# A change to a kernel

A Trainium2 kernel in raw Bass. Each change is traced through the code before it is run; then its result is given, and at the end why.

## The inputs

From the reference program:

~~~python
kernel_name = 'mk_gps_d2_gnn_r8_c6ac77'
~~~

The reference program's inputs, by name, type and shape:

~~~text
x: float32 [1250, 1024]
src: int32 [20000]
dst: int32 [20000]
edge_weight: float32 [20000]
L0_gnn_qmask: float32 [50, 60, 2]
L0_gnn_W1: float32 [1024, 512]
L0_gnn_b1: float32 [512]
L0_gnn_gate_w: float32 [4, 1024, 1]
L0_gnn_gate_b: float32 [4, 1]
L0_mix_Wq: float32 [1024, 1024]
L0_mix_bq: float32 [1024]
L0_mix_Wk: float32 [1024, 1024]
L0_mix_bk: float32 [1024]
L0_mix_Wv: float32 [1024, 1024]
L0_mix_bv: float32 [1024]
L0_mix_Wo: float32 [1024, 1024]
L0_mix_bo: float32 [1024]
L0_ffn_gate: float32 [1024, 8]
L0_ffn_experts_w1: float32 [8, 1024, 512]
L0_ffn_experts_w2: float32 [8, 512, 1024]
L0_ffn_experts_w3: float32 [8, 1024, 512]
L1_gnn_bias: float32 [1024]
L1_mix_q_w: float32 [1024, 1024]
L1_mix_q_b: float32 [1024]
L1_mix_k_w: float32 [1024, 1024]
L1_mix_k_b: float32 [1024]
L1_mix_v_w: float32 [1024, 1024]
L1_mix_v_b: float32 [1024]
L1_mix_o_w: float32 [1024, 1024]
L1_mix_o_b: float32 [1024]
L1_ffn_w_gate: int32 [384, 1024]
L1_ffn_w_up: int32 [384, 1024]
L1_ffn_w_down: int32 [1024, 384]
~~~

## The kernel

This version passes the check below. Parts that the changes do not touch are left out, as marked.

~~~python
from contextlib import contextmanager, ExitStack
import math
import numpy as np
import concourse.bass as bass
from concourse import mybir
F32, F32R, I32, U32, U16, BF16 = (mybir.dt.float32, mybir.dt.float32r, mybir.dt.int32, mybir.dt.uint32,
                                  mybir.dt.uint16, mybir.dt.bfloat16)
ALU = mybir.AluOpType
ACT = mybir.ActivationFunctionType
AX = mybir.AxisListType
P = 128
N = 1250
E = 20000
D = 1024
NH = 512
# ... lines 16 to 25 left out
EP, EK = 125, 160
# ... lines 27 to 38 left out
        self.sem = sem
# ... lines 40 to 110 left out
class Weights:
    def __init__(self, raw, kept, scale=None):
        self.raw, self.hi, self.lo, self.scale = raw, kept[:, 0], kept[:, 1], scale
    def make_hi(self, e, slot):
        return e.activation(self.hi[:, slot], self.raw[:, slot], ACT.Copy, scale=self.scale or 1.0)
# ... lines 116 to 123 left out
class Query:
    def __init__(self, raw, place):
        self.raw, self.hi, self.lo = raw[:, 0], *place
    def make_hi(self, e):
        return e.activation(self.hi, self.raw, ACT.Copy)
    def make_lo(self, e):
        return e.tensor_tensor(self.lo, self.raw, self.hi.bitcast(F32), ALU.subtract)
    def begin(self, e, ps, xh, xl):
        cut = lambda w: [w[:, k * P:(k + 1) * P] for k in range(KC)]
        return product(e, ps[:, 3, 0:width(0)], (cut(self.hi), cut(self.lo)), parts(xh, xl, 0))
# ... lines 134 to 143 left out
def tile(t):
    return slice(CUTS[t], CUTS[t + 1])
def width(t):
    return CUTS[t + 1] - CUTS[t]
# ... lines 148 to 167 left out
class Norm:
# ... lines 169 to 176 left out
    def moments_of(self, e, x, c):
# ... lines 178 to 185 left out
        e.reciprocal(self.at(self.rv, c), self.at(self.ve, c)).then_inc(self.inverse.sem)
# ... lines 187 to 199 left out
class Resident:
    signals = {}
    def __init__(self, p, units, width, raw, slots, ahead, kept, made=0, more=None, lent=()):
        there = kept.shape[2] * D // width
        extra = units - there - len(lent)
        own = p.sb("w", [P, 2, extra, width], F32R) if extra else None
        old = [kept[:, h].rearrange("p s (h n) -> p (s h) n", n=width) for h in range(2)]
        homes = [[old[h][:, u] for u in range(there)] + [l[h] for l in lent] + [own[:, h, u] for u in range(extra)]
# ... lines 208 to 224 left out
    def make_high(self, e, u):
        s = u % self.slots
        e.wait_ge(*self.loaded[u])
        e.activation(self.hi[u], self.raw[:, s], ACT.Copy).then_inc(self.high.sem)
# ... lines 229 to 238 left out
def sort_and_embed(nc, rest, xh, xl, x_dram, w_dram, bias_dram, x1, res, dram, idx, pay, spill, raw, then, xa, kept, ps, room, place, lent, xb):
    RING, PB, HR, LR, QC, TR, SHIFT = 4, 12, 3, 4, 16, 4, 17
# ... lines 241 to 247 left out
    with Phase(nc, "em", wall=False) as p:
# ... lines 249 to 254 left out
        ld, consts = p.raises("ld", ["bias"], 16), p.raises("consts", ["one", "ident"])
# ... lines 256 to 280 left out
        x1s, bias = room.take([P, 2, NH], F32), sb("bias", [P, NH])
# ... lines 282 to 289 left out
        own, lent = sb("loc", [EP + 1, LR - 1, PB, EK], BF16), lent[0:EP + 1].bitcast(BF16)
        loc = lambda i: own[:, i % LR] if i % LR < LR - 1 else lent.rearrange("p (b k) -> p b k", b=PB)
# ... lines 292 to 306 left out
        py, pg = [ps[:, 4 + b] for b in range(2)], two_banks(ps, 6)
# ... lines 308 to 314 left out
        def _(e):
# ... lines 316 to 333 left out
            e.dma_start(bias[:], bias_dram.broadcast_to([P, NH])).then_inc(ld.sem, 16)
# ... lines 335 to 397 left out
        def _(e):
# ... lines 399 to 438 left out
            for c in C:
# ... lines 440 to 443 left out
                for k in U:
# ... lines 445 to 450 left out
                    elif c == TC - 1 and k % 2:
# ... lines 452 to 481 left out
        def _(e):
            def split(c):
                r = rows_of(c)
                e.wait_ge(*turned[c])
                e.activation(xh[:, :, tokens(c)], px[c % 2][:, :, 0:r], ACT.Copy).then_inc(high.sem)
            def take(m):
# ... lines 488 to 492 left out
                e.activation(flat(loc(i)[:, 3 * j:3 * j + 3]), pg[0:EP + 1, 0:3 * EK], ACT.Copy).then_inc(local.sem)
            n.root(e, 0)
            n.root(e, 1)
            for u in U:
                w.make_high(e, u)
                if u == 1:
                    split(0)
                    e.wait_ge(*keys_in_rows["key"])
                    e.activation(key_t[:, 0], pg[:, 0:EP], ACT.Copy).then_inc(key_turned.sem)
                    e.activation(key_t[0:EK - P, 1], pg[0:EK - P, P:P + EP], ACT.Copy).then_inc(key_turned.sem)
# ... lines 503 to 517 left out
        def _(e):
# ... lines 519 to 577 left out
            e.wait_ge(*ld["bias"])
            for c in C:
# ... lines 580 to 662 left out
                e.tensor_tensor(x1_of(c)[0:r], py[b][0:r], bias[0:r], ALU.add).then_inc(evicted.sem)
# ... lines 664 to 692 left out
def project(nc, rest, tag, at, xh, xl, w_dram, base, out, raw, first, more, at_stored, base_stored, then, then_scale, xr, kept, ps, ar):
    SLOTS, MADE, BEGUN = 4, 4, 4
    with Phase(nc, tag, wall=False) as p:
# ... lines 696 to 712 left out
        py = [two_banks(ps, 4 + 2 * b) for b in range(2)]
# ... lines 714 to 746 left out
        def _(e):
# ... lines 748 to 776 left out
            for t in range(2):
                e.wait_ge(*low[(CUTS[t + 1] - 1) // P])
                product(e, ps[:, 4 + t, 0:width(t)], up.blocks(0, 0, KC), parts(xh, xl, t)).then_inc(begun.sem)
# ... lines 780 to 782 left out
            product(e, ps[:, 0, 0:width(0)], up.blocks(1, 0, KC), parts(xh, xl, 0)).then_inc(begun.sem)
        @block.scalar
        def _(e):
            def split_at(c):
                e.wait_ge(*at_in[c % 2][c])
                e.activation(xh[:, :, tokens(c)], ar[:, c % 2, :, 0:rows_of(c)], ACT.Copy).then_inc(at_high.sem)
            def split(c):
# ... lines 790 to 792 left out
                e.activation(xh[:, :, tokens(c)], px[c % 2][:, :, 0:r], ACT.Copy).then_inc(high.sem)
# ... lines 794 to 843 left out
def project_and_count(nc, rest, tag, at, w_dram, bias_dram, res, dram, c16, first, more, at_stored, xr, halves, ps, ox, ar0):
    SLOTS, MADE, HB, HOT, PAIR = 4, 4, TC // 2, 3, 2
    UN = HB * HOME
    with Phase(nc, tag, wall=False) as p:
# ... lines 848 to 856 left out
        s_in, b_in, consts = p.raises("s_in", ["slots"], 16), p.raises("b_in", ["bias"], 16), p.raises("consts", ["iota"])
# ... lines 858 to 867 left out
        ar, bias = [ar0, p.sb("ar", [P, KC, P])[:]], p.sb("bias", [P, D])
# ... lines 869 to 877 left out
        py = [two_banks(ps, b) for b in (2, 0)]
# ... lines 879 to 891 left out
        def _(e):
# ... lines 893 to 904 left out
            e.dma_start(bias[:], bias_dram.broadcast_to([P, D])).then_inc(b_in.sem, 16)
# ... lines 906 to 978 left out
        def _(e):
            def split_at(c):
# ... lines 981 to 984 left out
                e.activation(xh[c % 2][:, :, 0:r], ar[c % 2][:, :, 0:r], ACT.Copy).then_inc(at_high.sem)
            def make_real(g):
# ... lines 987 to 990 left out
                e.activation(hr[:, n % PAIR], hd[:, turn[g] % HOT, :, 0:TP], ACT.Copy).then_inc(cast.sem)
            def scale(g, from_, to):
                n = kept[g]
                for u in range(from_, to):
                    c = slot(g) + u
                    a = e.activation(ws[:, n % PAIR, u, 0], hs[:, turn[g] % HOT, u, 0:TP], ACT.Copy,
# ... lines 997 to 999 left out
            def note(sub):
# ... lines 1001 to 1003 left out
                e.activation(c16[0:TP, h * HB + f:h * HB + f + nb, nodes(i)], pc[nth[sub] % 2][0:TP, 0:nb, 0:TP],
                             ACT.Copy).then_inc(noted.sem)
            w.make_high(e, 4)
            e.wait_ge(*s_in["slots"])
            for t, field in ((s4, 0), (d4, 1)):
                e.activation(t[:], slots[:, :, field].unsqueeze(2).broadcast_to([P, NST, 4]), ACT.Copy).then_inc(fours.sem)
# ... lines 1010 to 1029 left out
        def _(e):
# ... lines 1031 to 1066 left out
            def rebase(c):
                t = xr[0:rows_of(c), c % 3]
                e.wait_ge(*x_in[c % 3][c])
                e.tensor_tensor(t, t, bias[0:rows_of(c)], ALU.add).then_inc(based.sem)
# ... lines 1071 to 1088 left out
            e.wait_ge(*b_in["bias"])
# ... lines 1090 to 1112 left out
def graph_overflow(nc, dram, c16, spill):
# ... lines 1114 to 1116 left out
    with Phase(nc, "gb") as p:
# ... lines 1118 to 1122 left out
        spare, here = p.sem("spare"), p.sem("here")
# ... lines 1124 to 1144 left out
        def turn(e, sem, value):
            e.wait_ge(sem, value)
            e.sem_inc(spare, 1)
# ... lines 1148 to 1168 left out
        def _(e):
            with some(e):
                meet(e)
                e.wait_ge(*split["wlo"])
                with e.Fori(0, TURNS) as i:
                    for h in range(2):
                        turn(e, done[h], i + 1)
                        turn(e, source[h], i + 1)
                        for u in range(UN):
                            c = i * BODY + (h * UN + u)
                            e.activation(wh[:, h, u], hs[:, h, u].bitcast(F32), ACT.Copy,
                                         scale=whi[:, bass.ds(c, 1)].bitcast(F32))
                            a = e.activation(wl[:, h, u], hs[:, h, u].bitcast(F32), ACT.Copy,
# ... lines 1182 to 1195 left out
                        turn(e, scaled[h], i + 1)
                        for u in range(UN):
                            o = pw[2 * h + u // 4][0:TP, u % 4]
                            e.matmul(o, hd[:, h, u, 0:TP], wh[:, h, u], start=True, stop=False)
                            m = e.matmul(o, hd[:, h, u, 0:TP], wl[:, h, u], start=False, stop=True)
                        m.then_inc(done[h])
        @block.vector
        def _(e):
            with some(e):
                meet(e)
                for h in range(2):
                    e.sem_inc(added[h], 1)
                e.wait_ge(*ld["offw"])
                e.tensor_copy(whi[:], slots[:, :, 2])
                e.drain()
                e.tensor_tensor(wlo[:], slots[:, :, 2], whi[:].bitcast(F32), ALU.subtract).then_inc(split.sem)
                e.wait_ge(*consts["zero"])
                e.tensor_copy(cacc[:, 0:NBUCK * TP], counted)
                def hot(i, h):
                    for field, out, sem in ((0, hs, source[h]), (1, hd, target[h])):
                        t = slots[:, bass.ds(i * BODY + h * UN, UN), field]
                        e.tensor_tensor(out[:, h], t.unsqueeze(2).broadcast_to([P, UN, P]),
                                        iot[:].unsqueeze(1).broadcast_to([P, UN, P]), ALU.is_equal).then_inc(sem)
                with e.Fori(0, TURNS) as i:
                    for h in range(2):
                        turn(e, done[h], i + 1)
                        hot(i, h)
                    for h in range(2):
                        turn(e, done[h], i + 2)
                        for u in range(UN):
                            c = i * BODY + (h * UN + u)
                            oc = e.value_load(offc[0:1, bass.ds(c, 1)], min_val=0, max_val=NBUCK * TP)
                            ow = e.value_load(offw[0:1, bass.ds(c, 1)], min_val=0, max_val=WB * WB * TP)
                            a, b = cacc[:, bass.ds(oc, TP)], wacc[:, bass.ds(ow, TP)]
                            e.tensor_tensor(a, a, pc[2 * h + u // 4][0:TP, u % 4, 0:TP], ALU.add)
                            i_ = e.tensor_tensor(b, b, pw[2 * h + u // 4][0:TP, u % 4, 0:TP], ALU.add)
                            if u < UN - 1:
                                e.drain()
                        i_.then_inc(added[h])
                        e.drain()
                e.tensor_copy(counted, cacc[:, 0:NBUCK * TP]).then_inc(counts.sem)
def attention(nc, rest, tag, xh, xl, at, w_dram, bq_dram, bkv_dram, softly, raw, first, then, xr, xr_free, kept, ps, begun, place, onto, slots_free, freed, settled, beside=None, taken=(), room=None):
    PAIRS, SLOTS, RING = KC, 4, 3
    W2, KW, KP = 2 * P, 2 * P + 2, 2 * P + 16
    K, V, Q = 0, 1, 2
    MADE = range(4)
    with Phase(nc, tag) as p:
        p.take(*first.loaded, *taken, *freed, begun, settled)
        J, C, T = range(PAIRS // 2), range(TC), range(NT)
        A, B = PAIRS - 2, PAIRS - 1
        made = [(0, K), (0, V), (1, K), (1, V), (1, Q)]
        for j in J[1:]:
            a, b = 2 * j, 2 * j + 1
            made += [(a, K), (a, V), (b, K), (a, Q), (b, V), (b, Q)]
        line = [(0, Q)] + made
        nth = {u: n for n, u in enumerate(line)}
        chunks = [(j, c) for j in J for c in C]
        tiles = [(q, t) for q in range(PAIRS) for t in T]
        outs = tiles[:-2 * NT] + [(A, 0), (A, 1), (B, 0), (A, 2), (B, 1), (B, 2)]
        chunk_nth, tile_nth, out_nth = ({u: n for n, u in enumerate(o)} for o in (chunks, tiles, outs))
        ld, consts = p.raises("ld", ["bq"], 16), p.raises("consts", [("mask", 0), ("mask", 1), "kv"])
        bld = p.raises("bld", J, 16)
        loaded = [p.raises(f"loaded{s}", line[SLOTS + s::SLOTS], 16) for s in range(SLOTS)]
        arrived = lambda u: first.loaded[nth[u]][u[0] * 3 + u[1]] if nth[u] < SLOTS else loaded[nth[u] % SLOTS][u]
        high, low = p.raises("high", made), p.raises("low", made)
        q_done, at_done = p.raises("q_done", tiles[1:]), p.raises("at_done", tiles)
        q_raw, q_exp, q_map, q_high, q_low = (p.raises(n, tiles) for n in ("q_raw", "q_exp", "q_map", "q_high", "q_low"))
        kv_done, m_used = p.raises("kv_done", chunks), p.raises("m_used", chunks)
        kv_raw, kv_exp, kv_map = (p.raises(n, chunks) for n in ("kv_raw", "kv_exp", "kv_map"))
        kv_high, kv_low = p.raises("kv_high", chunks), p.raises("kv_low", chunks)
        m_raw, m_high, m_low = (p.raises(n, J) for n in ("m_raw", "m_high", "m_low"))
        den_raw, at_out = p.raises("den_raw", outs), p.raises("at_out", outs)
        stored = [p.raises(f"stored{t}", range(PAIRS), 16) for t in T]
        kv_mapped = kv_map if softly else kv_raw
        own = lambda n, shape: room.take(shape, F32) if room else p.sb(n, shape)[:]
        bq, nbq = p.sb("bq", [P, KC]), p.sb("nbq", [P, KC])
        bkv, mask = own("bkv", [P, 2 * W2]), own("mask", [P, P])
        kvf, neg = own("kvf", [P, RING, 2 * W2]), own("neg", [P, RING, W2])
        kv = p.sb("kv", [P, 2, RING, 2, KP], F32R)
        qf, qn = own("qf", [P, TM]), own("qn", [P, TM])
# ... lines 1276 to 1282 stand in the diff
        wh, wl = kept[:, 0], kept[:, 1]
        ar, oh, ol, out_bank = onto
        pairs_in, at_high, at_low = p.raises("pairs_in", ["pairs"], 16), *(
            p.raises(n, ["pairs", "six", "last"]) for n in ("at_high", "at_low"))
        o_high, o_low = p.raises("o_high", MADE), p.raises("o_low", MADE)
        ahead, more = Ahead(p, raw, MADE), Ahead(p, raw, range(4, KC), "more")
        out = Weights(raw, kept)
        part = slice(0, A)
        MW = W2 if softly else P
        assert width(2) * 2 <= 512
        block = p.block()
        def num_den(q, t):
            if t == 2:
                b = bank[0 if q % 2 == 0 else 1 if q == B else 7]
                return b[:, 0:width(t)], b[:, width(t):2 * width(t)]
            n, d = ((7, 6), (4 if softly else 6, 5))[t]
            return bank[n][:, 0:width(t)], bank[d][:, 0:width(t)]
        def kv_slot(u):
            return 2 * (u[0] % 2) + u[1]
        def held(w, u):
            return place[w] if u[1] == Q else kept[:, w, kv_slot(u)]
        @block.sync
        def _(e):
            def load(u):
                n = nth[u]
                if n > SLOTS:
                    e.wait_ge(*low[line[n - SLOTS]])
                e.dma_start(raw[:, n % SLOTS], w_dram[u[0] * 3 + u[1]]).then_inc(loaded[n % SLOTS].sem, 16)
            def load_bias(j):
                e.dma_start(bkv[:], bkv_dram[j:j + 1].broadcast_to([P, 2 * W2])).then_inc(bld.sem, 16)
            def store(q, t):
                e.wait_ge(*at_out[q, t])
                e.dma_start(at[q, :, tile(t)], ats[:, tile(t)]).then_inc(stored[t].sem, 16)
            load((1, V))
            e.dma_start(bq[:], bq_dram, allow_slow_non_contiguous=True).then_inc(ld.sem, 16)
            load_bias(0)
            load((1, Q))
            for j in J:
                a, b = 2 * j, 2 * j + 1
                for t in T if j else ():
                    store(a - 1, t)
                if j < J[-1]:
                    for u in ((a + 2, K), (a + 2, V), (b + 2, K), (a + 2, Q)):
                        load(u)
                    e.wait_ge(*kv_raw[j, TC - 1])
                    load_bias(j + 1)
                    for u in ((b + 2, V), (b + 2, Q)):
                        load(u)
                    for t in T:
                        store(a, t)
            for s in MADE:
                e.wait_ge(*low[line[len(line) - SLOTS + s]])
                ahead.load(e, then, s)
            e.wait_ge(*stored[0][A - 1])
            e.dma_start(ar[:, part], at[part, :, tokens(0)].rearrange("k p n -> p k n")).then_inc(pairs_in.sem, 16)
            for s in MADE:
                e.wait_ge(*o_low[s])
                more.load(e, then, s)
            store(A, 0)
            store(A, 1)
            store(B, 0)
            store(A, 2)
            store(B, 1)
            store(B, 2)
        @block.gpsimd
        def _(e):
            e.wait_ge(*settled.last())
            for a in range(2):
                for b in range(2):
                    i = e.memset(mask[64 * a:64 * a + 64, 64 * b:64 * b + 64], 1.0 if a == b else 0.0)
                i.then_inc(consts.sem)
                e.wait_ge(*consts["mask", a])
# ... lines 1355 to 1360 stand in the diff
                beside(e, p)
        @block.tensor
        def _(e):
            def query(q, t):
                n = tile_nth[q, t]
                if n >= 2:
                    e.wait_ge(*q_raw[tiles[n - 2]])
                if t == 0:
                    e.wait_ge(*high[q, Q])
                cut = lambda k: slice(k * P, (k + 1) * P)
                o = q_bank(q, t)
                for k in range(KC):
                    e.matmul(o, place[0][:, cut(k)], xl[:, k, tile(t)], start=k == 0, stop=False)
                for k in range(KC):
                    e.matmul(o, place[0][:, cut(k)], xh[:, k, tile(t)], start=False, stop=False)
                if t == 0:
                    e.wait_ge(*low[q, Q])
                for k in range(KC):
                    m = e.matmul(o, place[1][:, cut(k)], xh[:, k, tile(t)], start=False, stop=k == KC - 1)
                m.then_inc(q_done.sem)
            def keys(j, c):
                n, o = chunk_nth[j, c], bank[c % 2][0:rows_of(c)]
                if n >= 2:
                    e.wait_ge(*kv_raw[chunks[n - 2]])
                if c == 0:
                    if j:
                        e.wait_ge(*at_out[2 * j - 2, 2])
                    e.wait_ge(*high[2 * j + 1, V])
                cut = lambda w, k: w[:, :, k * P:(k + 1) * P]
                for k in range(KC):
                    e.matmul(o, xl[:, k, tokens(c)], cut(wh, k), start=k == 0, stop=False)
                for k in range(KC):
                    e.matmul(o, xh[:, k, tokens(c)], cut(wh, k), start=False, stop=False)
                if c == 0:
                    e.wait_ge(*low[2 * j + 1, V])
                for k in range(KC):
                    m = e.matmul(o, xh[:, k, tokens(c)], cut(wl, k), start=False, stop=k == KC - 1)
                m.then_inc(kv_done.sem)
            def gather(j, c):
                r, s = rows_of(c), chunk_nth[j, c] % RING
                if c == 0:
                    e.wait_ge(*consts["kv"])
                    if j and softly:
                        e.wait_ge(*at_out[2 * j - 1, 1])
                e.wait_ge(*kv_low[j, c])
                for q in range(2):
                    o = bank[4 + q][:, 0:2 * (KW - P)] if softly else bank[4 + q][:, 0:W2]
                    for h in (1, 0):
                        m = e.matmul(o, kv[0:r, h, s, q, 0:P], kv[0:r, :, s, q, P:KW if softly else W2],
                                     start=c == 0 and h == 1, stop=c == TC - 1 and h == 0)
                m.then_inc(m_used.sem)
            def attend(q, t):
                n = tile_nth[q, t]
                e.wait_ge(*m_low[q // 2])
                e.wait_ge(*q_low[q, t])
                if t == 0 and q % 2 == 0 and q:
                    e.wait_ge(*at_out[q - 1, 2])
                elif t < 2 and q % 2:
                    e.wait_ge(*at_out[q - 1, t])
                elif t == 1 and q and not softly:
                    e.wait_ge(*at_out[q - 1, 1])
                elif t == 2 and q % 2 and q < B:
                    e.wait_ge(*at_out[q, 0])
                for cut, o in zip((slice(0, P), slice(P, W2))[:2 if softly else 1], num_den(q, t)):
                    e.matmul(o, mh[:, q % 2, cut], ql[:, tile(t)], start=True, stop=False)
                    e.matmul(o, mh[:, q % 2, cut], qh[:, tile(t)], start=False, stop=False)
                    m = e.matmul(o, ml[:, q % 2, cut], qh[:, tile(t)], start=False, stop=True)
                m.then_inc(at_done.sem)
            def begin_out(k):
                if k == 0:
                    e.wait_ge(*at_low["pairs"])
                    e.wait_ge(*q_raw[B, 2])
                e.wait_ge(*o_low[k])
                times(e, [(bank[out_bank + h], slice(h * 512, h * 512 + 512)) for h in range(2)],
                      (oh[:, k], ol[:, k]), (wh[:, k], wl[:, k]), k == 0, False)
            for j in J:
                a, b = 2 * j, 2 * j + 1
                for t in T:
                    if t or j:
                        query(a, t)
                    if j:
                        attend(a - 1, t)
                for c in C:
                    keys(j, c)
                    if c >= 2:
                        gather(j, c - 2)
                gather(j, TC - 2)
                query(b, 0)
                gather(j, TC - 1)
                query(b, 1)
                if j < J[-1]:
                    query(b, 2)
                    for t in T:
                        attend(a, t)
            attend(A, 0)
            attend(A, 1)
            query(B, 2)
            attend(A, 2)
            attend(B, 0)
            begin_out(0)
            begin_out(1)
            attend(B, 1)
            begin_out(2)
            begin_out(3)
            attend(B, 2)
            e.wait_ge(*at_out[A, 2])
            fill(e, bank[0], rest, 16 if softly else 6)
        @block.scalar
        def _(e):
            def hi(u):
                e.wait_ge(*arrived(u))
                if u[1] == Q:
                    e.wait_ge(*q_done[u[0] - 1, 2])
                elif u[0] >= 2:
                    e.wait_ge(*kv_done[u[0] // 2 - 1, TC - 1])
                else:
                    e.wait_ge(*slots_free[kv_slot(u)])
                e.activation(held(0, u), raw[:, nth[u] % SLOTS], ACT.Copy).then_inc(high.sem)
            def ask(q, t):
                b, o, f, n = bq[:, q:q + 1], q_bank(q, t), qf[:, tile(t)], qn[:, tile(t)]
                e.wait_ge(*(q_done[q, t] if q or t else begun["q"]))
                if q:
                    e.wait_ge(*q_low[q - 1, t])
                if softly:
                    e.activation(n, o, ACT.Relu, bias=nbq[:, q:q + 1], scale=-1.0)
                e.activation(f, o, ACT.Relu, bias=b).then_inc(q_raw.sem)
                e.drain()
                if softly:
                    e.activation(n, n, ACT.Exp, scale=-1.0).then_inc(q_exp.sem)
            def ask_high(q, t):
                if softly:
                    e.wait_ge(*q_map[q, t])
                if q:
                    e.wait_ge(*at_done[q - 1, t])
                e.activation(qh[:, tile(t)], qf[:, tile(t)], ACT.Copy).then_inc(q_high.sem)
            def den(q, t):
                if softly:
                    n = out_nth[q, t]
# ... lines 1499 to 1505 stand in the diff
                f = kvf[0:r, s].rearrange("p (q n) -> p q n", q=2)
                e.wait_ge(*kv_raw[j, c])
                if softly:
                    g = neg[0:r, s].rearrange("p (q n) -> p q n", q=2)
                    e.activation(g, f[:, :, 0:P], ACT.Relu, scale=-1.0)
                    e.drain()
                    e.activation(g, g, ACT.Exp, scale=-1.0).then_inc(kv_exp.sem)
                    e.wait_ge(*kv_map[j, c])
                if n >= RING:
                    e.wait_ge(*m_used[chunks[n - RING]])
                e.activation(kv[0:r, 0, s, :, 0:W2], f, ACT.Copy).then_inc(kv_high.sem)
            def memory(j):
                e.wait_ge(*m_raw[j])
                e.activation(mh[:, :, 0:MW], mf[:, :, 0:MW], ACT.Copy).then_inc(m_high.sem)
            def out_hi(s):
                e.wait_ge(*ahead.loaded[s][s])
                e.wait_ge(*kv_done[J[-1], TC - 1])
                out.make_hi(e, s).then_inc(o_high.sem)
            def pairs_high():
                e.wait_ge(*pairs_in["pairs"])
                e.wait_ge(*q_done[B, 2])
                e.activation(oh[:, part], ar[:, part], ACT.Copy).then_inc(at_high.sem)
            def one_high(q):
                e.wait_ge(*at_out[q, 0])
                e.activation(oh[:, q], ats[:, 0:P], ACT.Copy).then_inc(at_high.sem)
            hi((0, K))
            hi((0, V))
            e.wait_ge(*ld["bq"])
            e.activation(nbq[:], bq[:], ACT.Copy, scale=-1.0)
            e.drain()
            hi((1, K))
            hi((1, V))
            for t in xr_free if softly else ():
                e.wait_ge(*t.last())
            for j in J:
                a, b = 2 * j, 2 * j + 1
                if j == 0:
                    for t in T:
                        ask(a, t)
                    for t in T:
                        ask_high(a, t)
                    hi((b, Q))
                else:
                    ask(a, 0)
                    hi((b, V))
                    den(a - 1, 0)
                    ask_high(a, 0)
                    ask(a, 1)
                    den(a - 1, 1)
                    ask_high(a, 1)
                    hi((b, Q))
                    ask(a, 2)
                    den(a - 1, 2)
                    ask_high(a, 2)
                for c in C:
                    key(j, c)
                if j < J[-1]:
                    hi((a + 2, K))
                    ask(b, 0)
                    memory(j)
                    hi((a + 2, V))
                    ask(b, 1)
                    hi((b + 2, K))
                    hi((a + 2, Q))
                    ask(b, 2)
# ... lines 1571 to 1576 stand in the diff
            out_hi(1)
            ask(B, 1)
            out_hi(2)
            out_hi(3)
            den(A, 0)
            ask_high(B, 0)
            den(A, 1)
            ask_high(B, 1)
            ask(B, 2)
            pairs_high()
            ask_high(B, 2)
            one_high(A)
            den(B, 0)
            den(A, 2)
            one_high(B)
            den(B, 1)
            den(B, 2)
        @block.vector
        def _(e):
            def lo(u):
                e.wait_ge(*high[u])
                e.tensor_tensor(held(1, u), raw[:, nth[u] % SLOTS], held(0, u).bitcast(F32), ALU.subtract).then_inc(low.sem)
            def answer(q, t):
                if softly:
                    e.wait_ge(*q_exp[q, t])
                    e.tensor_tensor(qf[:, tile(t)], qf[:, tile(t)], qn[:, tile(t)], ALU.add).then_inc(q_map.sem)
            def ask_low(q, t):
                e.wait_ge(*q_high[q, t])
# ... lines 1605 to 1619 stand in the diff
            def key_low(j, c):
                r, s = rows_of(c), chunk_nth[j, c] % RING
                e.wait_ge(*kv_high[j, c])
                e.tensor_tensor(kv[0:r, 1, s, :, 0:W2], kvf[0:r, s].rearrange("p (q n) -> p q n", q=2),
                                kv[0:r, 0, s, :, 0:W2].bitcast(F32), ALU.subtract).then_inc(kv_low.sem)
            def key(j, c):
                r, s = rows_of(c), chunk_nth[j, c] % RING
                k = kvf[0:r, s].rearrange("p (q n) -> p q n", q=2)[:, :, 0:P]
                e.wait_ge(*kv_done[j, c])
                i = e.tensor_tensor(kvf[0:r, s], bank[c % 2][0:r], bkv[0:r], ALU.add)
                if softly:
                    i.then_inc(kv_raw.sem)
                    e.wait_ge(*kv_exp[j, c])
                    e.scalar_tensor_tensor(k, k, 0.0, neg[0:r, s].rearrange("p (q n) -> p q n", q=2),
                                           ALU.max, ALU.add).then_inc(kv_map.sem)
                else:
                    e.drain()
                    e.tensor_scalar(k, k, 0.0, None, ALU.max).then_inc(kv_raw.sem)
            def memory(j):
                e.wait_ge(*m_used[j, TC - 1])
                n = KW - P if softly else P
                for q in range(2):
                    both = bank[4 + q][:, 0:2 * n].rearrange("p (h n) -> p n h", h=2)
                    if softly:
                        e.tensor_copy(ks[:, q:q + 1], bank[4 + q][:, P:P + 1])
                    for d in range(2):
                        cut = slice(64 * d, 64 * d + 64)
                        i = e.tensor_reduce(mf[cut, q, cut], both[cut, cut], AX.X, ALU.add)
                if softly:
                    e.drain()
                    for q in range(2):
                        i = e.tensor_scalar(mf[:, q, P:W2], mask[:], ks[:, q:q + 1], None, ALU.mult)
                i.then_inc(m_raw.sem)
            def memory_low(j):
                e.wait_ge(*m_high[j])
                e.tensor_tensor(ml[:, :, 0:MW], mf[:, :, 0:MW], mh[:, :, 0:MW].bitcast(F32), ALU.subtract).then_inc(m_low.sem)
            def out_lo(s):
                e.wait_ge(*o_high[s])
                out.make_lo(e, s).then_inc(o_low.sem)
            def pairs_low():
                e.wait_ge(*at_high["pairs"])
                e.tensor_tensor(ol[:, part], ar[:, part], oh[:, part].bitcast(F32), ALU.subtract).then_inc(at_low.sem)
            def one_low(q, name):
                e.wait_ge(*at_high[name])
                e.tensor_tensor(ol[:, q], ats[:, 0:P], oh[:, q].bitcast(F32), ALU.subtract).then_inc(at_low.sem)
            for u in made[:4]:
                lo(u)
            for t in xr_free:
                e.wait_ge(*t.last())
            e.wait_ge(*consts["kv"])
            for j in J:
                a, b = 2 * j, 2 * j + 1
                if j == 0:
                    for t in T:
                        answer(a, t)
                    for t in T:
                        ask_low(a, t)
                    lo((b, Q))
                else:
                    answer(a, 0)
                    lo((b, V))
                    evict(a - 1, 0)
                    ask_low(a, 0)
                    answer(a, 1)
                    evict(a - 1, 1)
                    ask_low(a, 1)
                    lo((b, Q))
                    answer(a, 2)
                    evict(a - 1, 2)
                    ask_low(a, 2)
                e.wait_ge(*bld[j])
                for c in C:
                    if c:
                        key_low(j, c - 1)
                    key(j, c)
                key_low(j, TC - 1)
                if j < J[-1]:
                    lo((a + 2, K))
                    answer(b, 0)
                    memory(j)
# ... lines 1700 to 1716 left out
            evict(A, 0)
            ask_low(B, 0)
            evict(A, 1)
# ... lines 1720 to 1723 left out
            one_low(A, "six")
            e.drain()
            evict(B, 0)
            evict(A, 2)
# ... lines 1728 to 1741 left out
def graph_layer(nc, rest, tag, g, cnt, dram, zero, seats, res, res_stored, rows, xn, gate_dram, gate, logits, given):
    HOPS, HALF, RING, LATE, JOINT = 4, TC // 2, 4, 2, 3
# ... lines 1744 to 1746 left out
    with Phase(nc, tag) as p:
# ... lines 1748 to 1790 left out
        BANKS = ((0, 1, 2, 3, 4), (5, 6, 7, 0, 1))
# ... lines 1792 to 1850 left out
        def _(e):
# ... lines 1852 to 1882 left out
            for k in K:
                for h in range(2):
                    joint = T[-JOINT:] if (k, h) == halves[-1] else T[TC:]
                    for c in T[:TC - len(joint)]:
                        r = TP
                        own = [d for d in range(HALF) if BANKS[h][d] not in BANKS[1 - h]]
                        both = [d for d in range(HALF) if d not in own]
                        if c == 0:
# ... lines 1891 to 1894 left out
                            elif k:
# ... lines 1896 to 1903 left out
                        for d in own + both:
# ... lines 1905 to 1926 left out
        def _(e):
# ... lines 1928 to 1930 left out
            def copy_row(h, name):
                e.wait_ge(*ab_done[name])
                for n, b in enumerate(AB[h]):
                    at, w = h * HALF * TP + n * ABW, min(ABW, HALF * TP - n * ABW)
                    i = e.activation(ab[:, at:at + w], bank[b][:, 0:w], ACT.Copy)
# ... lines 1936 to 1938 left out
            for k in K:
                for h in range(2):
                    for s in range(TC + 1):
                        if s < TC:
# ... lines 1943 to 1949 left out
                            e.activation(th[0:r, b, 0:HWID[h]], ab[0:r, cols(h)], ACT.Tanh,
                                         bias=gsb[0:r, s:s + 1]).then_inc(th_done.sem)
                            if h == 0:
                                if (k, s) == (0, 0):
                                    e.wait_ge(*scales["dis"])
                                e.activation(gh[0:r, s], g[0:r, s], ACT.Copy, scale=dis[0:r, s:s + 1]).then_inc(g_high.sem)
                        if s >= 1:
# ... lines 1957 to 1962 left out
                            e.activation(ah[0:r, b, :, 0:TP], by_block(af[0:r, (c + 2 * h) % 4, 0:HWID[h]]),
                                         ACT.Copy).then_inc(a_high.sem)
                    if (k, h) != halves[-1]:
                        copy_row(1 - h, (k, 1 - h))
            def copy(c):
# ... lines 1968 to 1970 left out
                for b in range(2):
                    i = e.activation(xt[:, c % 2, b * 4:(b + 1) * 4],
                                     bank[2 + b][:].rearrange("p (k n) -> p k n", n=P)[:, :, 0:TP], ACT.Copy)
# ... lines 1974 to 1982 left out
            e.activation(flat(logits[:]), bank[4][0:TP, 0:len(SCORED) * EX], ACT.Copy)
        @block.vector
        def _(e):
# ... lines 1986 to 2014 left out
            def bias(h, k):
# ... lines 2016 to 2036 left out
            def aside(s, h, o, k, half):
# ... lines 2038 to 2042 left out
                elif (k, half) == (0, halves[-1]):
                    if s in (LATE + 1, LATE + 3, LATE + 5):
                        moments_of((s - LATE - 1) // 2)
                elif s == LATE + 1:
                    dots(gs, 1, first, first + 2)
                elif s == LATE + 2:
                    dots(gs, 1, first + 2, first + HALF)
                    e.drain()
                    if o == 1:
                        bias(o, k).then_inc(bias_ready.sem)
                elif LATE + 3 <= s <= LATE + 5:
                    d = first + 2 * (s - LATE - 3)
                    dots(ga, 0, d, min(d + 2, first + HALF))
                    if s == LATE + 5:
                        if o == 0:
                            bias(o, k).then_inc(bias_ready.sem)
                        e.drain()
                        halve(o)
                elif s == LATE + 6:
# ... lines 2062 to 2072 left out
            e.reciprocal(rdeg[:], deg[:]).then_inc(rdegrees.sem)
# ... lines 2074 to 2076 left out
            bias(0, 0).then_inc(bias_ready.sem)
# ... lines 2078 to 2088 left out
            for k in K:
                for h in range(2):
                    for s in range(TC + 1):
# ... lines 2092 to 2106 left out
                        if s == LATE:
                            if h:
                                e.wait_ge(*a_done[k, 0, TC - 1])
                            elif k:
# ... lines 2111 to 2133 left out
def route(nc, rest, tag, g, res, gate, logits, seats, seat, answer, share, plan, rows, early, x_in, w_dram, exraw, given, blank):
    with Phase(nc, tag) as p:
# ... lines 2136 to 2141 left out
        PAIRS = range(TC // 2)
# ... lines 2143 to 2154 left out
        io, step, before, tri, ones, ident = (given[n_] for n_ in ("io", "step", "before", "tri", "ones", "ident"))
# ... lines 2156 to 2186 left out
        def _(e):
            def copy(c):
# ... lines 2189 to 2192 left out
                e.activation(xt[:, b], px[b][:, :, 0:TP], ACT.Copy).then_inc(copied.sem)
            for c in C[H:]:
                e.activation(late[96:P, c - H], blank[96:P], ACT.Copy).then_inc(cleared.sem)
# ... lines 2196 to 2206 left out
            e.activation(ex[:], df[:], ACT.Exp).then_inc(raised.sem)
# ... lines 2208 to 2256 left out
        def _(e):
# ... lines 2258 to 2366 left out
            e.reciprocal(share[:, 0], sums[:])
# ... lines 2368 to 2371 left out
def experts(nc, rest, tag, seats, served, w_dram, plan, raw, units_in, xr, xr_free, raw_, then):
    RING = 6
    STEPS = range(NTILE + 1)
    with Phase(nc, tag, wall=False) as p:
# ... lines 2376 to 2399 left out
        py = p.ctx.enter_context(nc.psum_tensor(f"{tag}_py", [P, 2, HID], F32))
# ... lines 2401 to 2502 left out
        def _(e):
            def make_high(unit):
# ... lines 2505 to 2508 left out
                e.activation(wh[:, n % RING], raw[unit[1]], ACT.Copy).then_inc(high.sem)
            def split_x(i):
# ... lines 2511 to 2513 left out
                e.activation(xh[:, i % 2], px[:], ACT.Copy).then_inc(x_high.sem)
# ... lines 2515 to 2519 left out
            for n, (i, u) in enumerate(line):
# ... lines 2521 to 2524 left out
                if u == KC - 1:
# ... lines 2526 to 2529 left out
                    if i == 0:
                        e.wait_ge(*h_turned[i])
                        e.activation(flat(hh[:]), ph[:], ACT.Copy).then_inc(h_high.sem)
                if u == UNITS - 1:
# ... lines 2534 to 2536 left out
                    e.activation(y[i % 2], flat(py[:]), ACT.Copy).then_inc(served_.sem)
                    if i + 1 < NTILE:
                        e.wait_ge(*h_turned[i + 1])
                        e.activation(flat(hh[:]), ph[:], ACT.Copy).then_inc(h_high.sem)
# ... lines 2541 to 2569 left out
def serve(nc, rest, tag, xh, xl, served, answer, share, w_dram, bias_dram, bias2_dram, res, raw, first, res_stored, then, xr, served_last, kept, ps, place):
    with Phase(nc, tag, wall=False) as p:
# ... lines 2572 to 2578 left out
        ld, consts = p.raises("ld", ["bias", "bias2"], 16), p.raises("consts", ["one", "ident"])
# ... lines 2580 to 2591 left out
        bias, bias2 = p.sb("bias", [P, D]), xn[:, 1]
# ... lines 2593 to 2595 left out
        py = [two_banks(ps, 4 + 2 * b) for b in range(2)]
        block = p.block()
        @block.sync
        def _(e):
# ... lines 2600 to 2614 left out
            e.dma_start(bias[:], bias_dram.broadcast_to([P, D])).then_inc(ld.sem, 16)
# ... lines 2616 to 2677 left out
        def _(e):
            def split(c):
                r = TP
                e.wait_ge(*turned[c])
                e.activation(xh[:, :, nodes(c)], px[c % 2][:, :, 0:r], ACT.Copy).then_inc(high.sem)
# ... lines 2683 to 2698 left out
        def _(e):
# ... lines 2700 to 2720 left out
            def evict(c):
# ... lines 2722 to 2726 left out
                e.tensor_tensor(t, t, bias[0:r], ALU.add).then_inc(added.sem)
# ... lines 2728 to 2738 left out
            e.tensor_tensor(bias[:], bias[:], bias2, ALU.add)
# ... lines 2740 to 2755 left out
def gated_mlp(nc, tag, xh, xl, up_dram, down_dram, hc, dtype, scale, res, out, raw, first, res_stored, xr, kept, ps, begun, normed_low):
# ... lines 2757 to 2759 left out
    with Phase(nc, tag) as p:
# ... lines 2761 to 2809 left out
        def _(e):
            e.wait_ge(*normed_low.last())
            for i, t in ups:
# ... lines 2813 to 2816 left out
                if i or t > 1:
                    product(e, bank[GATE[t]][:, 0:width(t)], w.blocks(0, 0, KC), parts(xh, xl, t)).then_inc(gated.sem)
                if t == NT - 1:
                    if i:
                        e.wait_ge(*low[2 * i + 1])
                    for t_ in T if i else T[1:]:
                        if i:
                            e.wait_ge(*hidden[i - 1, t_])
                        product(e, bank[UP[t_]][:, 0:width(t_)], w.blocks(1, 0, KC), parts(xh, xl, t_)).then_inc(upped.sem)
# ... lines 2826 to 2840 left out
        def _(e):
# ... lines 2842 to 2844 left out
            for i in U:
# ... lines 2846 to 2848 left out
                for t in T:
# ... lines 2850 to 2852 left out
                    e.activation(sg[:, tile(t)], bank[GATE[t]][:, 0:width(t)], ACT.Silu).then_inc(silu.sem)
# ... lines 2854 to 2856 left out
                e.activation(dh[:, i], dr[i], ACT.Copy, scale=scale).then_inc(d_high.sem)
                for t in T:
                    e.wait_ge(*hidden[i, t])
                    e.activation(hh[:, i, tile(t)], hf[:, tile(t)], ACT.Copy).then_inc(h_high.sem)
        @block.vector
        def _(e):
# ... lines 2863 to 2865 left out
            for i in U:
# ... lines 2867 to 2873 left out
                for t in range(NT + 1):
                    if t < NT:
                        e.wait_ge(*up_done(i, t))
                        e.wait_ge(*silu[i, t])
                        e.tensor_tensor(hf[:, tile(t)], sg[:, tile(t)], bank[UP[t]][:, 0:width(t)], ALU.mult).then_inc(hidden.sem)
# ... lines 2879 to 2911 left out
        xr = ctx.enter_context(sb("xr", [P, 3, D]))[:]
# ... lines 2913 to 3011 left out
~~~

## The check

Each version is built for the chip and then run in the instruction-level simulator with its race detector on. The run must end, and the outputs must be finite and agree with the reference within bounds. A version can fail by a data race, a semaphore race, a deadlock, NaN or inf, wrong values, a read of memory that it has not written, or a refusal by the build. The simulator fills memory that was never written with NaN and refuses most reads of bytes that still belong to an earlier tile.

## Change 1, to the kernel above

~~~diff
--- before.py
+++ after.py
@@ -1276,7 +1276,9 @@
         qh, ql = p.sb("qh", [P, TM], F32R), p.sb("ql", [P, TM], F32R)
         ks, mf = p.sb("ks", [P, 2]), own("mf", [P, 2, W2])
         mh, ml = p.sb("mh", [P, 2, W2], F32R), p.sb("ml", [P, 2, W2], F32R)
+        eps = own("eps", [P, 2]) if softly else None
         spare = flat(xr)
+        near = spare[:, 2 * D + 512:3 * D]
         ats, dn = spare[:, 0:TM], [spare[:, D + 512 * b:D + 512 * b + 512] for b in (1, 2)]
         bank = [ps[:, b] for b in range(8)]
         q_bank = lambda q, t: bank[3 - tile_nth[q, t] % 2][:, 0:width(t)]
@@ -1355,6 +1357,8 @@
             for t in () if softly else xr_free[-1:]:
                 e.wait_ge(*t.last())
             e.memset(mf[:], 0.0)
+            if softly:
+                e.memset(eps[:], 1e-6)
             e.memset(kv[:, 0, :, :, W2:KW].bitcast(F32), 1.0)
             e.memset(kv[:, 1, :, :, W2:KW].bitcast(F32), 0.0).then_inc(consts.sem)
             if beside:
@@ -1499,7 +1503,13 @@
                     e.wait_ge(*at_done[q, t])
                     if n >= 2:
                         e.wait_ge(*at_out[outs[n - 2]])
-                    e.activation(dn[n % 2][:, 0:width(t)], num_den(q, t)[1], ACT.Copy, bias=1e-6).then_inc(den_raw.sem)
+                    d, i = num_den(q, t)[1], dn[n % 2][:, 0:width(t)]
+                    if q < A:
+                        e.activation(i, d, ACT.Copy, bias=1e-6).then_inc(den_raw.sem)
+                    else:
+                        e.activation(i, d, ACT.Ln, bias=eps[:, 0:1])
+                        e.drain()
+                        e.activation(i, i, ACT.Exp, scale=-1.0).then_inc(den_raw.sem)
             def key(j, c):
                 n, r = chunk_nth[j, c], rows_of(c)
                 s = n % RING
@@ -1571,6 +1581,8 @@
                     for t in T:
                         den(a, t)
                         ask_high(b, t)
+            if softly:
+                e.activation(eps[:, 1:2], eps[:, 0:1], ACT.Ln)
             out_hi(0)
             ask(B, 0)
             memory(J[-1])
@@ -1605,15 +1617,24 @@
                 e.tensor_tensor(ql[:, tile(t)], qf[:, tile(t)], qh[:, tile(t)].bitcast(F32), ALU.subtract).then_inc(q_low.sem)
             def evict(q, t):
                 o, i = num_den(q, t)[0], dn[out_nth[q, t] % 2][:, 0:width(t)]
+                z, y = near[:, 0:width(t)], ats[:, tile(t)]
                 if softly:
                     e.wait_ge(*den_raw[q, t])
-                    e.reciprocal(i, i)
+                    if q < A:
+                        e.reciprocal(i, i)
+                    else:
+                        e.drain()
+                        e.scalar_tensor_tensor(z, num_den(q, t)[1], 1e-6, i, ALU.add, ALU.mult)
                     e.drain()
                 else:
                     e.wait_ge(*at_done[q, t])
                 if q:
                     e.wait_ge(*stored[t][q - 1])
-                if softly:
+                if softly and q >= A:
+                    e.scalar_tensor_tensor(y, o, -1.0, i, ALU.mult, ALU.mult)
+                    e.drain()
+                    e.scalar_tensor_tensor(y, z, -2.0, y, ALU.add, ALU.mult).then_inc(at_out.sem)
+                elif softly:
                     e.tensor_tensor(ats[:, tile(t)], o, i, ALU.mult).then_inc(at_out.sem)
                 else:
                     e.tensor_copy(ats[:, tile(t)], o).then_inc(at_out.sem)
~~~

### Trace

1. The hunks, in order.
- Hunk 1: new SBUF tensor `eps` [P, 2] through `own`, softly only; new view `near = spare[:, 2 * D + 512:3 * D]` of `xr`.
- Hunk 2: GpSimd `e.memset(eps[:], 1e-6)` ahead of the two `kv` memsets; the last of those raises `consts`.
- Hunk 3: ScalarE `den` for q >= A becomes Ln with pointer bias `eps[:, 0:1]`, drain, then Exp in place on `dn[n % 2]`; `den_raw` moves to the Exp.
- Hunk 4: ScalarE Ln from `eps[:, 0:1]` into `eps[:, 1:2]`, before `out_hi(0)`, with no semaphore.
- Hunk 5: VectorE `evict` for q >= A writes `z` in `near`, reads the denominator bank of PSUM, and writes `ats` in two steps; `at_out` rides on the second.

2. Layout of `spare`. `xr` is [P, 3, D], 3072 columns. `dn[0]` is 1024 + 512 = 1536..2048, `dn[1]` is 2048..2560, `near` is 2560..3072. `ats` is 0..TM; TM and CUTS are left out, but the passing code already keeps `ats` apart from `dn[0]`. `near` is 512 wide like each `dn`, and `width(t)` fits a `dn`. The views are disjoint and in bounds.

3. May VectorE write `near` yet? Earlier phases used slot 2 of `xr`. The vector block runs `for t in xr_free: e.wait_ge(*t.last())` before its loop, and `dn[1]` in the same slot is released by those waits. Within this phase the printed users of `xr` are `ats`, `dn` and `near`. The arguments `place`, `onto`, `raw`, `room` and `beside` come from left-out lines, so whether one of them lies in columns 2560..3072 is not shown. `z` is written before it is read in every `evict`.

4. Who writes `eps` before the first read? GpSimd writes it, then `e.memset(kv[:, 1, :, :, W2:KW]...).then_inc(consts.sem)` raises `consts["kv"]`. The memset of `eps` carries no increment of its own. The Trainium skill, GPSIMD Engine Reference, says each core serves its own 16 partitions of every instruction in turn, and that completion needs all eight cores. Both memsets span all 128 partitions and neither reads the other's output, so the increment on the later one follows each core's share of the earlier. ScalarE has no direct wait on `consts`. The chain: the vector block runs `e.wait_ge(*consts["kv"])` before its j loop, its `key(j, c)` raises `kv_raw`, and ScalarE `key` runs `e.wait_ge(*kv_raw[j, c])` from j = 0 on. The first read of `eps` comes after the j = 3 trip. It is ordered.

5. When is the memory of `eps` free? The memset stands after `e.wait_ge(*settled.last())`, beside `e.memset(mf[:], 0.0)`, and `mask` from the same `own` is written after that wait alone. If `room` serves, its capacity is left out; growth is 8 bytes a partition and no sum can be formed.

6. Hunk 4 and its neighbours. The diff's indentation places it after the j loop, once. It reads column 0 and writes column 1: no overlap. Column 1 was written by the GpSimd memset, ordered by step 4, and nothing reads it later. `den` reads column 0 only, so no read after write arises on ScalarE. Neighbours are `key(3, TC - 1)` and `out_hi(0)`, which touch other tensors. ln(1e-6) is about -13.8, finite.

7. `den` for q >= A. KC is 8 from `D // P` sized cuts, so A = 6, B = 7. `outs` ends (6,0), (6,1), (7,0), (6,2), (7,1), (7,2) at n = 18..23 with NT = 3, using `dn` 0, 1, 0, 1, 0, 1. The scalar order `den(A,0)`, `den(A,1)`, `den(B,0)`, `den(A,2)`, `den(B,1)`, `den(B,2)` matches. One increment per call remains. Ln to Exp is split by `e.drain()`. `den(5, t)` in the j = 3 trip has q < A and keeps the old path. Overwriting `dn[n % 2]` waits for `at_out[outs[n - 2]]`, raised by the last instruction of that `evict`.

8. New VectorE read of the denominator bank. Softly banks: t = 0 numerator 7, denominator 6; t = 1 numerator 4, denominator 5; t = 2 both halves in bank 0 for q = 6, bank 1 for q = 7. The read follows `den_raw[q, t]`, hence `at_done[q, t]` and the ScalarE Ln read. Can TensorE overwrite the bank first?
- Bank 6: `attend(7, 0)` waits `at_out[6, 0]` by `elif t < 2 and q % 2`.
- Bank 5: `attend(7, 1)` waits `at_out[6, 1]` by the same line.
- Bank 0: `fill(e, bank[0], ...)` follows `e.wait_ge(*at_out[A, 2])`.
- Bank 1: `attend(7, 2)` is its last printed writer.
`at_out` now follows the denominator read in each case.

9. Does `begin_out` write a denominator bank? It writes `bank[out_bank + h]`, h = 0, 1, from `begin_out(0)` on, after `at_low["pairs"]` and `q_raw[B, 2]`. `out_bank` comes from left-out lines. The printed waits narrow it: the pair accumulates across `attend(B, 1)` (banks 4, 5) and `attend(B, 2)` (bank 1), while banks 7 and 6 hold (7,0) with no wait for their readers. Only banks 2 and 3 remain, the `q_bank` pair that `q_raw[B, 2]` frees. No conflict with the new read.

10. Bank collision between ScalarE and VectorE. The Trainium skill, PSUM page, says two engines on one bank and quadrant collide even when both read. During `evict(6,0)` on banks 6, 7, ScalarE may be in `den(6,1)` on bank 5 or `ask` on 2, 3; `den(7,0)` on bank 6 waits `at_out[6, 0]` (n - 2 = 18). During `evict(6,1)` on 4, 5: `den(7,1)` needs `at_done[7, 1]`, behind `at_out[6, 1]`. Banks 0 and 1 are each read by one `den`, finished before `den_raw`. All disjoint.

11. VectorE hazards and legality. The Trainium skill, VectorE page, warns that a read after write on this engine needs explicit ordering. `z` of the previous `evict` is read by its last instruction; the new leading `e.drain()` precedes the rewrite. A drain separates the `z` write from later use, and another separates the two `y` steps. The first `y` write follows `stored[t][q - 1]`; the read of `ats[:, 0:P]` by `one_low(A, "six")` is drained before `evict(B, 0)`, and `one_high(A)` precedes it through `at_high`. Each new instruction has at most one PSUM tensor input, fp32; the last has two SBUF inputs starting at partition 0. `evict(B, 1)` and `evict(B, 2)` are in left-out lines.

12. Values. i = exp(-ln(d + eps)) approximates 1/(d + eps). z = (d + eps)·i; y = (-o)·i; final y = (z - 2)·(-o·i) = o·i·(2 - z). This is one Newton step with the right sign, so a table error e in i shrinks to about e². The denominator is a sum of products of positive features (relu plus exp), so Ln gets a positive argument and stays finite.

13. Forecast. No certain fault was found. The riskiest new access is the VectorE read of banks 6 and 5, closed by `e.wait_ge(*at_out[q - 1, t])` in `attend`; next is the ScalarE read of `eps`, ordered through `consts["kv"]` and `kv_raw`. Open points lie in left-out lines: other tenants of `near` and the capacity of `room`. The version should pass.

Verdict before the run: it passes the check (chance of passing: 77 in 100).

### Result

The version passed the check. It also gave the right result on a Trainium2 chip.

## Why change 1 passed

A near version failed with a data race:

~~~text
RaceCondition: Single-core race (core 0)
WRITE(xr) without proper synchronization with prior op READ(xr) which is DVE instruction #482, but this WRITE is only synchronized with DVE instructions through #481.
Prior Instruction I-5308 : DVE TensorScalarPtr out=[dt.float32@xr_set:[[3072, 128], [1, 512]]] in=[dt.float32@xr_set+2560:[[3072, 128], [1, 512]], -2, dt.float32@xr_set:[[3072, 128], [1, 512]]] op0=AluOpType.add reverse0=False op1=AluOpType.mult reverse1=False apply_transpose=False is_tensor_scalar_addr=False is_scalar_tensor_tensor=True is_tensor_tensor_scan=False negate_second_output=False  update:S[m0_at_out]++1
[cut]
~~~

From that version to this one:

~~~diff
--- before.py
+++ after.py
@@ -1624,4 +1624,5 @@
                         e.reciprocal(i, i)
                     else:
+                        e.drain()
                         e.scalar_tensor_tensor(z, num_den(q, t)[1], 1e-6, i, ALU.add, ALU.mult)
                     e.drain()
~~~

The most fragile place is `near`, a single buffer that every `evict` with q >= A reuses on VectorE. One `evict` ends with `e.scalar_tensor_tensor(y, z, -2.0, y, ALU.add, ALU.mult).then_inc(at_out.sem)`, which reads `z`. The next begins by writing `z` again. In `evict(A, 1)` its wait on `den_raw[q, t]` carries no `at_out` later than `at_out[outs[n - 2]]`, two evictions back, so it does not cover that read. The wait on `stored[t][q - 1]` comes after the write. The `e.drain()` ahead of `e.scalar_tensor_tensor(z, num_den(q, t)[1], 1e-6, i, ALU.add, ALU.mult)` supplies the order.

The near version lacks only that drain. Its message shows the prior instruction I-5308 reading `xr_set+2560`, 512 wide, with scalar -2 and raising `m0_at_out`: 2 × 1024 + 512 = 2560 is `near`. Its output starts at offset 0, which fits t = 0. The writer is cut from the message. The diff fixes it as a `z` write, the one instruction between the missing drain and the next drain. The first exposed pair is `evict(A, 0)` and `evict(A, 1)`, since only `ask_low(B, 0)` stands between them.

The rule comes from the message and the diff: on VectorE, an instruction that overwrites, without itself reading, what an earlier compute instruction read needs a wait or a drain between them, as the `z` write does here. No chip run of the near version is shown. The lines are new, so the earlier kernel had no such hazard.

The trace in hindsight. The forecast was right. Step 11 decided it: "the new leading `e.drain()` precedes the rewrite" names the line whose absence races. It cited the read-after-write warning, while this hazard is write after read. Step 13 ranked the reads of banks 6 and 5 as riskiest and did not list `near` reuse.



Steps 2, 3 and 5 rested on left-out lines (TM, the tenants of `near`, the capacity of `room`); step 7 inferred KC = 8 and NT = 3; step 9 inferred `out_bank` from the waits. The pass settles, for the checker, that `near` has no unordered tenant, `eps` fits, and `begin_out` meets no new read.

To carry over. When a change adds a single scratch buffer that successive calls on one engine read last and write first, check that a drain or a wait covering the previous call's final read stands before the rewrite. A wait inherited from a two-slot ring reaches only two calls back.
